# A change to a kernel

A Trainium2 kernel in raw Bass. Each change is traced through the code before it is run; then its result is given, and at the end why.

## The inputs

The reference program's inputs, by name, type and shape:

~~~text
L0_attn_x: float32 [1, 2048, 128]
L0_attn_Wd_q_w: float32 [128, 64]
L0_attn_Wd_q_b: float32 [64]
L0_attn_Wu_q_w: float32 [64, 128]
L0_attn_Wu_q_b: float32 [128]
L0_attn_Wq_r_w: float32 [64, 128]
L0_attn_Wq_r_b: float32 [128]
L0_attn_Wk_r_w: float32 [128, 128]
L0_attn_Wk_r_b: float32 [128]
L0_attn_Wd_kv_w: float32 [128, 64]
L0_attn_Wd_kv_b: float32 [64]
L0_attn_Wu_k_w: float32 [64, 128]
L0_attn_Wu_k_b: float32 [128]
L0_attn_Wu_v_w: float32 [64, 128]
L0_attn_Wu_v_b: float32 [128]
L0_attn_Wo_w: float32 [128, 128]
L0_attn_Wo_b: float32 [128]
L0_ffn_Wr: float32 [128, 9]
L0_ffn_Wg: float32 [9, 128, 352]
L0_ffn_Wu: float32 [9, 128, 352]
L0_ffn_Wd: float32 [9, 352, 128]
~~~

## The kernel

This version passes the check below. Parts that the changes do not touch are left out, as marked.

~~~python
from contextlib import ExitStack
import numpy as np
import concourse.bass as bass
from concourse import mybir
F32 = mybir.dt.float32
F16 = mybir.dt.float16
BF16 = mybir.dt.bfloat16
I32 = mybir.dt.int32
ALU = mybir.AluOpType
ACT = mybir.ActivationFunctionType
AX = mybir.AxisListType
P = 128
T = 2048
D = 128
NT = T // P
E = 9
F = 352
K2 = 2
SLOT_TILES = (K2 * T + E * (P - 1)) // P
FCH = [(0, 128), (128, 128), (256, 96)]
HC = len(FCH)
LN_EPS = 1e-5
# ... lines 23 to 28 stand in the diff
ROPE_BASE = 10000.0
SCORE_SCALE = float(1.0 / np.sqrt(np.float32(H + 64 + DQ)))
CH = 512
NC = T // CH
PARTS = 3
ROWS = PARTS * PARTS * HD
SHIFT_ROW = ROWS
KR = 96
SLOTS = 3
GB = 3
AW = {n: i for i, n in enumerate(["ct", "uq", "qr", "qrs", "uk", "kr", "krs", "uv", "wo"])}
AB = {n: i for i, n in enumerate(["ct", "uq", "qr", "qrs", "uk", "kr", "krs"])}
CONST_COLS = {}
_at = 0
for _n, _w in [("ident", P), ("lower", P), ("ones", P), ("iota", P), ("emark", E), ("jramp", SLOT_TILES),
# ... lines 44 to 63 left out
    head = (p[:, None] // HD == np.arange(H)[None, :])
# ... lines 65 to 89 left out
def macaron_block(nc, ins, const, rope_cos, rope_sin, attn_w, attn_b, attn_rows, out):
    with ExitStack() as ctx:
        def sb(name, shape, dt):
            return ctx.enter_context(nc.sbuf_tensor(name, shape, dt))
        def sem(name):
            return ctx.enter_context(nc.semaphore(name))
        def dram(name, shape, dt):
            return nc.dram_tensor(name, shape, dt, kind="Internal").ap()
        cst = sb("cst", [P, CONST_W], F32)
        X = sb("X", [P, NT, D], F32)
        XN = sb("XN", [P, NT, D], F32)
        XNT = sb("XNT", [P, T], F32)
# ... lines 102 to 105 left out
        mv = sb("mv", [P, NT, 2], F32)
        var = sb("var", [P, NT], F32)
        rstd = sb("rstd", [P, NT], F32)
        newt = sb("newt", [P, NT], F32)
        lower_b = sb("lower_b", [P, P], BF16)
        ones_b = sb("ones_b", [P, P], BF16)
        slot_h = sb("slot_h", [P, P, K2 * NT], F16)
# ... lines 113 to 123 stand in the diff
        top = sb("top", [P, K2, NT], F32)
        first = sb("first", [P, K2, NT], F32)
        both = sb("both", [P, NT, E], BF16)
# ... lines 127 to 146 left out
        yt = sb("yt", [P, RING, D], F32)
# ... lines 148 to 154 stand in the diff
        aw = sb("aw", [P, len(AW), D], F32)
# ... lines 156 to 158 left out
        ct = sb("ct", [P, T], F32)
        parts = wcur[:, :, :, :].rearrange("p b g n -> p (b g n)").bitcast(BF16).rearrange("p (b a n) -> p b a n", b=2, a=PARTS)
        V = sb("V", [P, NT, D], F32)
# ... lines 162 to 167 stand in the diff
        largest = sb("largest", [1, 1], F32)
        safe = sb("safe", [1, 1], I32)
        smax = sb("smax", [P, 2, P], F32)
# ... lines 171 to 183 stand in the diff
            a, w = CONST_COLS[name]
            return cst[:, a:a + w]
        ident = c("ident")
        const_in = sem("const_in")
        x_in = [sem(f"x_in{q}") for q in range(4)]
        denom_done = sem("denom_done")
# ... lines 190 to 192 left out
        vstep = sem("vstep")
        class LnSems:
# ... lines 195 to 201 stand in the diff
            def __init__(self, n):
                self.ln = LnSems(n)
                self.xn_out = sem(f"{n}_xn_out")
                self.logits = sem(f"{n}_logits")
# ... lines 206 to 223 left out
                self.y_ps = sem(f"{n}_y_ps")
# ... lines 225 to 231 stand in the diff
        aw_in = sem("aw_in")
        ct_ps = sem("ct_ps")
        ct_done = sem("ct_done")
        rot_ps = sem("rot_ps")
        lin_ps = sem("lin_ps")
        mixed = sem("mixed")
# ... lines 238 to 243 stand in the diff
        norms = sem("norms")
        parts_out = [sem(f"parts_out{b}") for b in range(2)]
        v_ps = sem("v_ps")
        v_done = sem("v_done")
        pads = sem("pads")
# ... lines 249 to 251 left out
        const_rows = sem("const_rows")
# ... lines 253 to 257 left out
        m_step = sem("m_step")
# ... lines 259 to 270 stand in the diff
        a_Tc = sem("a_Tc")
        proj = sem("proj")
        x_attn = sem("x_attn")
        out_done = sem("out_done")
        vcount = [0]
        def chain(dve, inst):
# ... lines 277 to 285 stand in the diff
                last = nc.vector.bn_aggr(mv[:, i, :], stats[:, i, :])
            chain(dve, last)
            chain(dve, nc.vector.tensor_scalar(var[:, :], mv[:, :, 1], LN_EPS, None, ALU.add))
            nc.vector.tensor_copy(newt[:, :], var[:, :]).then_inc(s.var, 1)
            dve.wait_ge(s.sd, 1)
            chain(dve, nc.vector.reciprocal(rstd[:, :], newt[:, :]))
# ... lines 292 to 313 stand in the diff
                    behind(g - 1)
            if behind:
                behind(3)
        def bc(ap, shape):
# ... lines 318 to 326 stand in the diff
                chain(dve, nc.vector.tensor_reduce(first[:, k, :], tmpE[:, k], AX.X, ALU.min))
# ... lines 328 to 334 stand in the diff
            chain(dve, nc.vector.tensor_reduce(tot[:, :], PS[:, 4, 0:NT * E].rearrange("p (i e) -> p e i", e=E), AX.X, ALU.add))
# ... lines 336 to 356 left out
            for g in range(K2):
                q = slice(g * NT, (g + 1) * NT)
                nc.vector.tensor_tensor(OB[:, :, q], slot_h[:, :, q], bc(place_h[:, 1:2, q], [P, P, NT]), ALU.is_equal).then_inc(s.onehot, 1)
            chain(dve, nc.vector.tensor_tensor(passed[:, :, :], bc(tend[:, :].unsqueeze(1), [P, SLOT_TILES, E]),
                                               bc(c("jramp").unsqueeze(2), [P, SLOT_TILES, E]), ALU.is_le))
            chain(dve, nc.vector.tensor_reduce(texp[:, :], passed[:, :, :], AX.X, ALU.add))
# ... lines 363 to 372 stand in the diff
            dve.wait_ge(s.exp2, 1)
# ... lines 374 to 376 left out
            nc.vector.tensor_tensor(wts[:, 1, :], wts[:, 1, :], wts[:, 0, :], ALU.mult).then_inc(s.wts, 1)
        def route_scalar(act, s):
            act.wait_ge(s.top2, 1)
            nc.scalar.activation(wts[:, 1, :], wts[:, 1, :], ACT.Exp).then_inc(s.exp2, 1)
            act.wait_ge(pads, 1)
            nc.scalar.activation(warm[:, :], warm[:, :], ACT.Silu)
# ... lines 383 to 388 left out
        def route_tensor(pe, s):
# ... lines 390 to 397 left out
            for q in range(n):
                k = q // NT
                if q % NT == 0:
                    pe.wait_ge(s.onehot, k + 1)
# ... lines 402 to 407 stand in the diff
                                  skip_runtime_bounds_check_because="the offset was clamped to the last expert's")
        def tile_transpose_x(pe, s, j, r):
            pe.wait_ge(s.xg[r % RING], (j - r % RING) * (16 // RING) + 16)
            nc.tensor.transpose(PS[:, 0, 0:P], xg[:, r % RING, :], ident).then_inc(s.xgT_ps, 1)
# ... lines 412 to 497 left out
        def experts_gpsimd(pool, s, f):
# ... lines 499 to 512 left out
            for j in range(SLOT_TILES):
                if j + RING < SLOT_TILES:
# ... lines 515 to 521 stand in the diff
            yv = y_dram[f].rearrange("(k p i) d -> p k i d", k=K2, i=NT)
            for q in range(4):
                for k in range(K2):
                    sp.dma_start(Y[:, k, 4 * q:4 * q + 4, :], yv[:, 1 - k, 4 * q:4 * q + 4, :]).then_inc(s.y_in[q], 16)
# ... lines 526 to 532 left out
        def combine_vector(dve, s, q):
            dve.wait_ge(s.wts, 1)
# ... lines 535 to 594 stand in the diff
                act.wait_ge(ct_ps, c_ + 1)
                nc.scalar.activation(ct[:, c_ * CH:(c_ + 1) * CH], PS[:, 2, :], ACT.Identity, bias=ab[:, AB["ct"]:AB["ct"] + 1]).then_inc(ct_done, 1)
            compressed(0)
# ... lines 598 to 611 stand in the diff
            dve.wait_ge(rope_in, 32)
            def third(u):
                dve.wait_ge(part1, u + 1)
                nc.vector.tensor_tensor(parts[:, u % 2, 2, :], temp[:, REST, u % 2, :], parts[:, u % 2, 1, :], ALU.subtract).then_inc(part2, 1)
            for u in range(UNITS):
                c_, b = u // 2, u % 2
                cols = slice(c_ * CH, (c_ + 1) * CH)
                rot, rots, lin = ((3, 4, 5), (6, 7, 0))[b]
                names = (("kr", "krs", "uk"), ("qr", "qrs", "uq"))[b]
                bias = [ab[:, AB[n]:AB[n] + 1] for n in names]
                dve.wait_ge(rot_ps, u + 1)
                if u >= 2:
                    dve.wait_ge(full_q, u - 1)
# ... lines 625 to 637 stand in the diff
            dve.wait_ge(nmax_T, 1)
            chain(dve, nc.vector.tensor_reduce(nrow[:, :], PS[0:1, 2, 0:P].rearrange("p (c m) -> p m c", m=2 * H), AX.X, ALU.max))
            chain(dve, nc.vector.tensor_tensor(bound[:, :], nrow[:, 0:H], nrow[:, H:], ALU.mult))
            chain(dve, nc.vector.tensor_reduce(largest[:, :], bound[:, :], AX.X, ALU.max))
# ... lines 642 to 656 stand in the diff
                    pool.wait_ge(square, u - 1)
                nc.gpsimd.tensor_tensor(temp[:, FULL, b, :], temp[:, T1, b, :], temp[:, T2, b, :], ALU.add).then_inc(full_q, 1)
                pool.wait_ge(part0, u + 1)
                if u >= 2:
# ... lines 661 to 675 stand in the diff
                                  skip_runtime_bounds_check_because="a comparison's result")
# ... lines 677 to 703 left out
        def maxima_vector(dve):
# ... lines 705 to 712 left out
            nc.vector.tensor_scalar(snext[:, :, :], PS[:, 0, 0:2 * P].rearrange("p (b n) -> p b n", b=2), -1.0, None, ALU.mult).then_inc(m_step, 1)
            for a in range(PARTS):
# ... lines 715 to 717 left out
                nc.vector.tensor_tensor(snext[:, :, :], snext[:, :, :], sparts[:, a, :, :], ALU.subtract).then_inc(m_step, 1)
# ... lines 719 to 725 stand in the diff
                             ones_b[0:PARTS, :].unsqueeze(1).to_broadcast([PARTS, NT, P])).then_inc(const_rows, 16)
            sp.dma_start(shift_dram.rearrange("a h (i n) -> (a h) i n", n=P),
# ... lines 728 to 740 stand in the diff
            with sp.Fori(1, H // SLOTS) as n:
# ... lines 742 to 749 left out
        def attention_tensor(pe):
            def scores(u0, v, half):
# ... lines 752 to 762 stand in the diff
                for k in range(2):
# ... lines 764 to 766 left out
            def values(u0, v):
                fixed = isinstance(u0, int)
# ... lines 769 to 771 left out
                if kt == 0:
                    hh = (u0 // NT if fixed else u0 * SLOTS) + v // NT
                    pe.wait_ge(head_v, hh + 1)
                    if not (fixed and hh == 0):
                        pe.wait_ge(o_copied, hh)
                pe.wait_ge(exped, U * 2 + 2)
                for q in range(NC):
# ... lines 779 to 804 stand in the diff
            scores(0, 0, 0)
# ... lines 806 to 812 left out
            last = (H // SLOTS) * BODY
# ... lines 814 to 820 stand in the diff
                U = (u0 if fixed else u0 * BODY) + v
                for half in range(2):
                    g = 2 * v + half
                    act.wait_ge(score, U * 2 + (half + 1))
# ... lines 825 to 836 left out
        def attention_vector(dve):
            def head_values(h, r):
                if not (isinstance(h, int) and h < SLOTS):
                    dve.wait_ge(pv, (h - SLOTS + 1) * NT)
                cols = slice(HD * h, HD * h + HD) if isinstance(h, int) else bass.ds(h * HD, HD)
                nc.vector.tensor_copy(vslot[:, r, :, 0:HD], V[:, :, cols]).then_inc(head_v, 1)
# ... lines 843 to 860 stand in the diff
                maxima_vector(dve)
# ... lines 862 to 887 left out
        def project(pe, g):
            pe.wait_ge(a_Tc, g + 1)
# ... lines 890 to 906 stand in the diff
        @block.sync
        def _(sp):
            for q in range(4):
                sp.dma_start(X[:, 4 * q:4 * q + 4, :], x_rows[:, 4 * q:4 * q + 4, :]).then_inc(x_in[q], 16)
# ... lines 911 to 916 left out
            ffn_sync(sp, S[0], 0)
# ... lines 918 to 924 stand in the diff
        def _(dve):
# ... lines 926 to 956 stand in the diff
            prepare_scalar(act)
# ... lines 958 to 961 left out
            experts_scalar(act, S[1])
# ... lines 963 to 988 stand in the diff
    nc = bacc.Bacc("TRN2", target_bir_lowering=False, num_devices=1)
# ... lines 990 to 994 left out
    weights, biases, rows = pack_attention({n: a for n, a in inputs.items() if n.startswith("L0_attn_") and n != "L0_attn_x"})
# ... lines 996 to 1000 left out
~~~

## The check

Each version is built for the chip and then run in the instruction-level simulator with its race detector on. The run must end, and the outputs must be finite and agree with the reference within bounds. A version can fail by a data race, a semaphore race, a deadlock, NaN or inf, wrong values, a read of memory that it has not written, or a refusal by the build. The simulator fills memory that was never written with NaN and refuses most reads of bytes that still belong to an earlier tile.

## Change 1, to the kernel above

~~~diff
--- before.py
+++ after.py
@@ -23,6 +23,7 @@
 SCORE_SAFE = 60.0
 RING = 4
 NO_ROW = K2 * T
+POOL_TILES = (3, 7, 11)
 H = 16
 HD = 8
 DQ = 64
@@ -113,11 +114,11 @@
         tile_h = sb("tile_h", [P, SLOT_TILES, K2 * NT], F16)
         token_h = sb("token_h", [P, K2 * NT], F16)
         place_h = sb("place_h", [P, 2, K2 * NT], F16)
-        row_0 = sb("row_0", [P, SLOT_TILES], F32)
         row_any = sb("row_any", [P, SLOT_TILES], F32)
         row_1st = sb("row_1st", [P, SLOT_TILES], F32)
         row_none = sb("row_none", [P, SLOT_TILES], F32)
         warm = sb("warm", [P, 1], F32)
+        zeros_b = sb("zeros_b", [P, CH], BF16)
         L = sb("L", [P, NT, E], F32)
         tmpE = sb("tmpE", [P, K2, NT, E], F32)
         pick = sb("pick", [P, K2, NT, E], F32)
@@ -148,7 +149,7 @@
         shared = sb("shared", [P, SLOTS * T], F32)
         Y = shared[:, 0:K2 * T].rearrange("p (k i d) -> p k i d", k=K2, d=D)
         OB = shared[:, K2 * T:].bitcast(F16).rearrange("p (q n) -> p q n", q=P)
-        temp = shared[:, 0:10 * CH].rearrange("p (a b n) -> p a b n", a=5, b=2)
+        temp = shared[:, 0:8 * CH].rearrange("p (a b n) -> p a b n", a=4, b=2)
         EXP = shared[:, :].rearrange("p (b n) -> p b n", n=T)
         cosT = sb("cosT", [P, T], F32)
         sinT = sb("sinT", [P, T], F32)
@@ -162,6 +163,8 @@
         qslot = sb("qslot", [P, SLOTS, T], BF16)
         kslot = sb("kslot", [P, SLOTS, T], BF16)
         vslot = sb("vslot", [P, SLOTS, NT, 32], F32)
+        square_b = sb("square_b", [P, 2, CH], BF16)
+        hsum_b = sb("hsum_b", [P, 2 * 32], BF16)
         nmax = sb("nmax", [P, 1], F32)
         nrow = sb("nrow", [1, 2 * H], F32)
         bound = sb("bound", [1, H], F32)
@@ -171,13 +174,14 @@
         snext = sb("snext", [P, 2, P], F32)
         sparts = sb("sparts", [P, PARTS, 2, P], BF16)
         zeros48 = sb("zeros48", [PARTS * H, P], BF16)
-        Osb = sb("Osb", [P, CH], F32)
-        denom = sb("denom", [P, 4, 4], F32)
+        Oq = sb("Oq", [P, CH], F32)
+        denom = sb("denom", [P, NT], F32)
         A = XN
         AT = XNT
         PS = ctx.enter_context(nc.psum_tensor("PS", [P, 8, CH], F32))
         xn_dram = [dram(f"xn_dram{f}", [T, D], F32) for f in range(2)]
-        qk_dram = [dram(f"qk_dram{n}", [PARTS, P, T], BF16) for n in range(2)]
+        k_dram = dram("k_dram", [P, PARTS, T], BF16)
+        q_dram = dram("q_dram", [H, PARTS, HD, T], BF16)
         shift_dram = dram("shift_dram", [PARTS, H, T], BF16)
         y_dram = [dram(f"y_dram{f}", [K2 * T, D], F32) for f in range(2)]
         def c(name):
@@ -195,7 +199,9 @@
             def __init__(self, n):
                 self.var = sem(f"{n}_var")
                 self.sd = sem(f"{n}_sd")
+                self.rstd = sem(f"{n}_rstd")
                 self.xn = sem(f"{n}_xn")
+                self.xn4 = sem(f"{n}_xn4")
                 self.T = sem(f"{n}_T")
                 self.xnT = sem(f"{n}_xnT")
         class FfnSems:
@@ -225,7 +231,9 @@
                 self.y = sem(f"{n}_y")
                 self.y_out = [sem(f"{n}_y_out{s}") for s in range(RING)]
                 self.y_in = [sem(f"{n}_y_in{q}") for q in range(4)]
+                self.x1 = sem(f"{n}_x1")
                 self.xq = sem(f"{n}_xq")
+                self.xq3 = sem(f"{n}_xq3")
         S = [FfnSems("f0"), FfnSems("f1")]
         aln = LnSems("ln_a")
         rope_in = sem("rope_in")
@@ -238,6 +246,8 @@
         full_q = sem("full_q")
         part0 = sem("part0")
         rest1 = sem("rest1")
+        full_last = sem("full_last")
+        rest_last = sem("rest_last")
         part1 = sem("part1")
         part2 = sem("part2")
         square = sem("square")
@@ -259,12 +269,13 @@
         m_shift = sem("m_shift")
         m_out = sem("m_out")
         head_in = [sem(f"head_in{r}") for r in range(SLOTS)]
+        first_q = sem("first_q")
+        first_k = sem("first_k")
         head_v = sem("head_v")
         score = sem("score")
         exped = sem("exped")
         pv = sem("pv")
         o_copied = sem("o_copied")
-        o_T = sem("o_T")
         o_norm = sem("o_norm")
         bias_o = sem("bias_o")
         a_T = sem("a_T")
@@ -277,9 +288,9 @@
             inst.then_inc(vstep, 1)
             vcount[0] += 1
             dve.wait_ge(vstep, vcount[0])
-        def layernorm_vector(dve, s, x_ready):
-            for i in range(NT):
-                x_ready(i)
+        def layernorm_vector(dve, s, x_ready, order=range(NT)):
+            for n, i in enumerate(order):
+                x_ready(n)
                 last = nc.vector.bn_stats(stats[:, i, :], X[:, i, :])
             chain(dve, last)
             for i in range(NT):
@@ -292,22 +303,35 @@
             chain(dve, nc.vector.tensor_tensor(newt[:, :], rstd[:, :], rstd[:, :], ALU.mult))
             chain(dve, nc.vector.tensor_tensor(newt[:, :], newt[:, :], var[:, :], ALU.mult))
             chain(dve, nc.vector.tensor_scalar(newt[:, :], newt[:, :], -0.5, 1.5, ALU.mult, ALU.add))
-            chain(dve, nc.vector.tensor_tensor(rstd[:, :], rstd[:, :], newt[:, :], ALU.mult))
+            nc.vector.tensor_tensor(rstd[:, :], rstd[:, :], newt[:, :], ALU.mult).then_inc(s.rstd, 1)
+            dve.wait_ge(s.rstd, 1)
             for i in range(NT):
-                nc.vector.tensor_scalar(XN[:, i, :], X[:, i, :], mv[:, i, 0:1], rstd[:, i:i + 1],
-                                        ALU.subtract, ALU.mult).then_inc(s.xn, 1)
+                if i not in POOL_TILES:
+                    nc.vector.tensor_scalar(XN[:, i, :], X[:, i, :], mv[:, i, 0:1], rstd[:, i:i + 1],
+                                            ALU.subtract, ALU.mult).then_inc(s.xn, 1)
+        def layernorm_gpsimd(pool, s):
+            pool.wait_ge(s.rstd, 1)
+            for i in POOL_TILES:
+                nc.gpsimd.tensor_scalar(XN[:, i, :], X[:, i, :], mv[:, i, 0:1], rstd[:, i:i + 1],
+                                        ALU.subtract, ALU.mult).then_inc(s.xn4, 1)
         def layernorm_scalar(act, s):
             act.wait_ge(s.var, 1)
             nc.scalar.activation(newt[:, :], newt[:, :], ACT.Sqrt).then_inc(s.sd, 1)
             for g in range(4):
                 act.wait_ge(s.T, g + 1)
                 nc.scalar.copy(XNT[:, g * CH:(g + 1) * CH], PS[:, g % 2, :]).then_inc(s.xnT, 1)
+        def keep_warm(count, bank=7):
+            for _ in range(count):
+                nc.tensor.matmul(PS[:, bank, :], zeros_b[:, 0:P], zeros_b[:, :], start=True, stop=True)
         def layernorm_tensor(pe, s, behind=None):
             for g in range(4):
                 if g >= 2:
                     pe.wait_ge(s.xnT, g - 1)
                 for k in range(4):
-                    pe.wait_ge(s.xn, 4 * g + k + 1)
+                    if 4 * g + k in POOL_TILES:
+                        pe.wait_ge(s.xn4, g + 1)
+                    else:
+                        pe.wait_ge(s.xn, 3 * g + k + 1)
                     last = nc.tensor.transpose(PS[:, g % 2, k * P:(k + 1) * P], XN[:, 4 * g + k, :], ident)
                 last.then_inc(s.T, 1)
                 if behind and g >= 1:
@@ -318,9 +342,9 @@
             return ap.to_broadcast(shape)
         def route_vector(dve, s):
             dve.wait_ge(s.logits, 1)
-            chain(dve, nc.vector.tensor_copy(L[:, :, :], PS[:, 2, 0:NT * E].rearrange("p (i e) -> p i e", e=E)))
-            src = L[:, :, :]
+            logits = PS[:, 2, 0:NT * E].rearrange("p (i e) -> p i e", e=E)
             for k in range(K2):
+                src = (logits, L[:, :, :])[k]
                 chain(dve, nc.vector.tensor_reduce(top[:, k, :], src, AX.X, ALU.max))
                 chain(dve, nc.vector.tensor_tensor(tmpE[:, k], src, bc(top[:, k, :].unsqueeze(2), [P, NT, E]), ALU.is_equal))
                 chain(dve, nc.vector.tensor_tensor(tmpE[:, k], tmpE[:, k], bc(c("emark").unsqueeze(1), [P, NT, E]), ALU.mult))
@@ -328,7 +352,7 @@
                 chain(dve, nc.vector.tensor_tensor(pick[:, k], bc(c("emark").unsqueeze(1), [P, NT, E]),
                                                    bc(first[:, k, :].unsqueeze(2), [P, NT, E]), ALU.is_equal))
                 if k == 0:
-                    chain(dve, nc.vector.scalar_tensor_tensor(L[:, :, :], pick[:, 0], -3.0e38, L[:, :, :], ALU.mult, ALU.add))
+                    chain(dve, nc.vector.scalar_tensor_tensor(L[:, :, :], pick[:, 0], -3.0e38, logits, ALU.mult, ALU.add))
             nc.vector.tensor_tensor(both[:, :, :], pick[:, 0], pick[:, 1], ALU.add).then_inc(s.both, 1)
             nc.vector.tensor_tensor(wts[:, 1, :], top[:, 1, :], top[:, 0, :], ALU.subtract).then_inc(s.top2, 1)
             dve.wait_ge(s.ranks, 1)
@@ -363,10 +387,10 @@
             nc.vector.tensor_scalar(woff[:, 0, :], texp[:, :], float(E - 1), float(2 * F), ALU.min, ALU.mult)
             nc.vector.tensor_scalar(woff[:, 1, :], texp[:, :], float(E - 1), float(3 * D), ALU.min, ALU.mult).then_inc(s.woff, 1)
             dve.wait_ge(s.slots, 1)
-            chain(dve, nc.vector.tensor_copy(row_0[:, :], PS[:, 5, 0:SLOT_TILES]))
-            chain(dve, nc.vector.tensor_tensor(row_any[:, :], PS[:, 5, SLOT_TILES:2 * SLOT_TILES], row_0[:, :], ALU.add))
+            row_0 = PS[:, 5, 0:SLOT_TILES]
+            chain(dve, nc.vector.tensor_reduce(row_any[:, :], PS[:, 5, 0:K2 * SLOT_TILES].rearrange("p (k t) -> p t k", k=K2), AX.X, ALU.add))
             nc.vector.tensor_scalar(idx[:, 0, :], row_any[:, :], -1.0, 0.0, ALU.add, ALU.max).then_inc(s.idx, 1)
-            nc.vector.tensor_scalar(row_1st[:, :], row_0[:, :], 0.0, float(T), ALU.is_gt, ALU.mult)
+            nc.vector.tensor_scalar(row_1st[:, :], row_0, 0.0, float(T), ALU.is_gt, ALU.mult)
             chain(dve, nc.vector.tensor_scalar(row_none[:, :], row_any[:, :], 0.0, float(NO_ROW + 1), ALU.is_equal, ALU.mult))
             chain(dve, nc.vector.tensor_tensor(row_1st[:, :], row_1st[:, :], row_any[:, :], ALU.add))
             nc.vector.scalar_tensor_tensor(idx[:, 1, :], row_none[:, :], -1.0, row_1st[:, :], ALU.add, ALU.add).then_inc(s.idx, 1)
@@ -402,6 +426,7 @@
                 last = nc.tensor.matmul(PS[:, 5, k * SLOT_TILES:(k + 1) * SLOT_TILES], OB[:, :, q], OA[:, :, q],
                                         start=(q % NT == 0), stop=(q % NT == NT - 1))
             last.then_inc(s.slots, 1)
+            keep_warm(11)
         def load_offset(engine, which, j):
             return nc.values_load(woff[0:1, which, j:j + 1] if isinstance(j, int) else woff[0:1, which, bass.ds(j, 1)],
                                   engines=[engine], min_val=0, max_val=(E - 1) * (2 * F, 3 * D)[which],
@@ -515,7 +540,8 @@
                     gather(j + RING)
                 scatter(j)
         def ffn_sync(sp, s, f):
-            sp.wait_ge(s.ln.xn, NT)
+            sp.wait_ge(s.ln.xn, NT - len(POOL_TILES))
+            sp.wait_ge(s.ln.xn4, len(POOL_TILES))
             sp.dma_start(xn_dram[f].rearrange("(p i) d -> p i d", i=NT), XN[:, :, :]).then_inc(s.xn_out, 16)
             for r in range(RING):
                 sp.wait_ge(s.y_out[r], 16 * SLOT_TILES // RING)
@@ -535,60 +561,91 @@
             dve.wait_ge(s.y_in[q], 32)
             for i in range(4 * q, 4 * q + 4):
                 last = nc.vector.scalar_tensor_tensor(X[:, i, :], Y[:, 0, i, :], wts[:, 0, i:i + 1], X[:, i, :], ALU.mult, ALU.add)
-            dve.wait_ge(s.z, q + 1)
-            chain(dve, last)
-            nc.vector.tensor_tensor(X[:, 4 * q:4 * q + 4, :], X[:, 4 * q:4 * q + 4, :], Y[:, 1, 4 * q:4 * q + 4, :], ALU.add).then_inc(s.xq, 1)
-        def ahead(dve, update, done):
+            if q < 3:
+                last.then_inc(s.x1, 1)
+            else:
+                dve.wait_ge(s.z, 4)
+                chain(dve, last)
+                nc.vector.tensor_tensor(X[:, 12:16, :], X[:, 12:16, :], Y[:, 1, 12:16, :], ALU.add).then_inc(s.xq3, 1)
+        def x_updated(eng, s, q):
+            if q < 3:
+                eng.wait_ge(s.xq, q + 1)
+            else:
+                eng.wait_ge(s.xq3, 1)
+        def combine_gpsimd(pool, s):
+            for q in range(3):
+                pool.wait_ge(s.z, q + 1)
+                pool.wait_ge(s.x1, q + 1)
+                nc.gpsimd.tensor_tensor(X[:, 4 * q:4 * q + 4, :], X[:, 4 * q:4 * q + 4, :], Y[:, 1, 4 * q:4 * q + 4, :], ALU.add).then_inc(s.xq, 1)
+        def ahead(dve, update, wait_done):
             def x_ready(i):
                 if i % 4 == 0:
                     if i == 0:
                         update(0)
                     if i // 4 + 1 < 4:
                         update(i // 4 + 1)
-                    dve.wait_ge(done, i // 4 + 1)
+                    wait_done(i // 4)
             return x_ready
         UNITS = 2 * NC
-        T1, T2, FULL, REST, SQ = range(5)
+        T1, T2, FULL, REST = range(4)
+        def prepare_product(bank, w, rhs):
+            return nc.tensor.matmul(PS[:, bank, :], aw[:, AW[w], :], rhs, start=True, stop=True)
+        def prepare_first(pe, g):
+            if g == 0:
+                pe.wait_ge(aw_in, 64)
+                pe.wait_ge(aln.xnT, 1)
+                prepare_product(2, "ct", XNT[:, 0:CH]).then_inc(ct_ps, 1)
+                prepare_product(3, "kr", XNT[:, 0:CH])
+            elif g == 1:
+                prepare_product(4, "krs", XNT[:, 0:CH]).then_inc(rot_ps, 1)
         def prepare_tensor(pe):
-            def mm(bank, w, rhs):
-                return nc.tensor.matmul(PS[:, bank, :], aw[:, AW[w], :], rhs, start=True, stop=True)
+            mm = prepare_product
+            def values_product(c_):
+                for i in range(4 * c_, 4 * c_ + 4):
+                    last = nc.tensor.matmul(PS[:, 2, i % 4 * P:(i % 4 + 1) * P], ct[:, i * P:(i + 1) * P], aw[:, AW["uv"], :],
+                                            start=True, stop=True)
+                last.then_inc(v_ps, 1)
             def norm(u):
                 c_, half = u // 2, u % 2
                 pe.wait_ge(square, u + 1)
-                hs = c("hsum")[:, 32 * half:32 * half + 32]
-                nc.tensor.matmul(PS[32 * c_:32 * c_ + 32, 1, :], hs, temp[:, SQ, u % 2, :],
+                hs = hsum_b[:, 32 * half:32 * half + 32]
+                nc.tensor.matmul(PS[32 * c_:32 * c_ + 32, 1, :], hs, square_b[:, u % 2, :],
                                  start=(half == 0), stop=(half == 1)).then_inc(norms, 1)
-            pe.wait_ge(aw_in, 64)
-            pe.wait_ge(aln.xnT, NC)
-            mm(2, "ct", XNT[:, 0:CH]).then_inc(ct_ps, 1)
             for c_ in range(NC):
                 cols = slice(c_ * CH, (c_ + 1) * CH)
                 if c_ >= 1:
                     pe.wait_ge(mixed, 2 * c_ - 1)
-                mm(3, "kr", XNT[:, cols])
-                mm(4, "krs", XNT[:, cols]).then_inc(rot_ps, 1)
+                    mm(3, "kr", XNT[:, cols])
+                    mm(4, "krs", XNT[:, cols]).then_inc(rot_ps, 1)
                 pe.wait_ge(ct_done, c_ + 1)
                 mm(5, "uk", ct[:, cols]).then_inc(lin_ps, 1)
-                for i in range(4):
-                    last = nc.tensor.matmul(PS[:, 2, i * P:(i + 1) * P], ct[:, c_ * CH + i * P:c_ * CH + (i + 1) * P], aw[:, AW["uv"], :],
-                                            start=True, stop=True)
-                last.then_inc(v_ps, 1)
+                if c_ < NC - 1:
+                    values_product(c_)
                 if c_ >= 1:
                     pe.wait_ge(mixed, 2 * c_)
+                else:
+                    pe.wait_ge(aln.xnT, NC)
                 mm(6, "qr", ct[:, cols])
                 mm(7, "qrs", ct[:, cols]).then_inc(rot_ps, 1)
                 mm(0, "uq", ct[:, cols]).then_inc(lin_ps, 1)
+                if c_ == NC - 1:
+                    values_product(c_)
                 if c_ + 1 < NC:
                     pe.wait_ge(v_done, c_ + 1)
                     mm(2, "ct", XNT[:, (c_ + 1) * CH:(c_ + 2) * CH]).then_inc(ct_ps, 1)
                 if c_ >= 1:
                     norm(2 * c_ - 2)
                     norm(2 * c_ - 1)
+            pe.wait_ge(mixed, UNITS - 1)
+            keep_warm(4, 4)
             norm(UNITS - 2)
+            keep_warm(8, 4)
             norm(UNITS - 1)
+            keep_warm(10, 4)
             pe.wait_ge(nmax_done, 1)
             pe.wait_ge(v_done, NC)
             nc.tensor.transpose(PS[0:1, 2, 0:P], nmax[:, :], ident).then_inc(nmax_T, 1)
+            keep_warm(8, 4)
         def prepare_scalar(act):
             act.wait_ge(aw_in, 64)
             def compressed(c_):
@@ -598,14 +655,20 @@
             for u in range(UNITS):
                 if u % 2 == 1 and u // 2 + 1 < NC:
                     compressed(u // 2 + 1)
-                act.wait_ge(full_q, u + 1)
+                if u < UNITS - 1:
+                    act.wait_ge(full_q, u + 1)
+                else:
+                    act.wait_ge(full_last, 1)
                 if u >= 2:
-                    act.wait_ge(parts_out[u % 2], 16 * (u // 2))
+                    act.wait_ge(parts_out[u % 2], (16, 16 * PARTS)[u % 2] * (u // 2))
                 nc.scalar.copy(parts[:, u % 2, 0, :], temp[:, FULL, u % 2, :]).then_inc(part0, 1)
                 if u >= 2:
                     act.wait_ge(norms, u - 1)
-                nc.scalar.activation(temp[:, SQ, u % 2, :], temp[:, FULL, u % 2, :], ACT.Square).then_inc(square, 1)
-                act.wait_ge(rest1, u + 1)
+                nc.scalar.activation(square_b[:, u % 2, :], temp[:, FULL, u % 2, :], ACT.Square).then_inc(square, 1)
+                if u < UNITS - 1:
+                    act.wait_ge(rest1, u + 1)
+                else:
+                    act.wait_ge(rest_last, 1)
                 nc.scalar.copy(parts[:, u % 2, 1, :], temp[:, REST, u % 2, :]).then_inc(part1, 1)
         def prepare_vector(dve):
             dve.wait_ge(aw_in, 64)
@@ -625,13 +688,20 @@
                 chain(dve, nc.vector.scalar_tensor_tensor(temp[:, T1, b, :], PS[:, rot, :], bias[0], cosT[:, cols], ALU.add, ALU.mult))
                 nc.vector.scalar_tensor_tensor(temp[:, T2, b, :], PS[:, rots, :], bias[1], sinT[:, cols], ALU.add, ALU.mult)
                 dve.wait_ge(lin_ps, u + 1)
-                nc.vector.scalar_tensor_tensor(temp[:, T1, b, :], PS[:, lin, :], bias[2], temp[:, T1, b, :], ALU.add, ALU.add).then_inc(mixed, 1)
-                if b == 0:
+                last = nc.vector.scalar_tensor_tensor(temp[:, T1, b, :], PS[:, lin, :], bias[2], temp[:, T1, b, :], ALU.add, ALU.add)
+                last.then_inc(mixed, 1)
+                if u == UNITS - 1:
+                    dve.wait_ge(mixed, UNITS)
+                    dve.wait_ge(square, u - 1)
+                    nc.vector.tensor_tensor(temp[:, FULL, b, :], temp[:, T1, b, :], temp[:, T2, b, :], ALU.add).then_inc(full_last, 1)
+                if b == (1 if c_ == NC - 1 else 0):
                     dve.wait_ge(v_ps, c_ + 1)
                     nc.vector.tensor_tensor(V[:, 4 * c_:4 * c_ + 4, :], PS[:, 2, :].rearrange("p (i d) -> p i d", d=D),
                                             bc(bv_rows[:, :].unsqueeze(1), [P, 4, D]), ALU.add).then_inc(v_done, 1)
                 if u >= 1:
                     third(u - 1)
+            dve.wait_ge(part0, UNITS)
+            nc.vector.tensor_tensor(temp[:, REST, 1, :], temp[:, FULL, 1, :], parts[:, 1, 0, :], ALU.subtract).then_inc(rest_last, 1)
             third(UNITS - 1)
             dve.wait_ge(norms, UNITS)
             nc.vector.tensor_reduce(nmax[:, :], PS[:, 1, :], AX.X, ALU.max).then_inc(nmax_done, 1)
@@ -642,15 +712,16 @@
             nc.vector.tensor_scalar(safe[:, :], largest[:, :], (SCORE_SAFE / SCORE_SCALE) ** 2, None, ALU.is_le).then_inc(safe_done, 1)
         def pads_gpsimd(pool):
             nc.gpsimd.memset(warm[:, :], 0.0)
+            nc.gpsimd.memset(zeros_b[:, :].bitcast(F32), 0.0).then_inc(pads, 1)
             nc.gpsimd.memset(vslot[:, :, :, :], 0.0).then_inc(pads, 1)
             nc.gpsimd.memset(zeros48[:, :].bitcast(F32), 0.0).then_inc(pads, 1)
-            pool.wait_ge(pads, 2)
+            pool.wait_ge(pads, 3)
             nc.gpsimd.memset(qslot[64:P, :, :].bitcast(F32), 0.0)
             nc.gpsimd.memset(kslot[64:P, :, :].bitcast(F32), 0.0).then_inc(pads, 1)
-            pool.wait_ge(pads, 3)
+            pool.wait_ge(pads, 4)
             nc.gpsimd.memset(vslot[:, :, :, HD:HD + 1], 1.0).then_inc(pads, 1)
         def prepare_gpsimd(pool):
-            for u in range(UNITS):
+            for u in range(UNITS - 1):
                 b = u % 2
                 pool.wait_ge(mixed, u + 1)
                 if u >= 2:
@@ -661,15 +732,20 @@
                     pool.wait_ge(part2, u - 1)
                 nc.gpsimd.tensor_tensor(temp[:, REST, b, :], temp[:, FULL, b, :], parts[:, b, 0, :], ALU.subtract).then_inc(rest1, 1)
         def load_head(sp, h, r, done):
+            load_k(sp, h, r, slice(0, T), done)
+            load_q(sp, h, r, slice(0, T), done)
+        def load_k(sp, h, r, cols, done):
             rows = slice(HD * h, HD * h + HD) if isinstance(h, int) else bass.ds(h * HD, HD)
-            for i in range(PARTS):
-                to = slice(PARTS * HD * i, PARTS * HD * (i + 1))
-                sp.dma_start(kslot[to, r, :], qk_dram[0][:, rows, :]).then_inc(done, 16)
-                sp.dma_start(qslot[to, r, :], qk_dram[1][i:i + 1, rows, :].to_broadcast([PARTS, HD, T])).then_inc(done, 16)
+            k = k_dram[rows, :, cols].rearrange("d j n -> (d j) n").unsqueeze(0)
+            sp.dma_start(kslot[0:ROWS, r, cols], k.to_broadcast([PARTS, HD * PARTS, cols.stop - cols.start])).then_inc(done, 16)
+        def load_q(sp, h, r, cols, done):
+            head = slice(h, h + 1) if isinstance(h, int) else bass.ds(h, 1)
+            q = q_dram[head, :, :, cols].rearrange("h i d n -> (h i d) n").unsqueeze(1)
+            sp.dma_start(qslot[0:ROWS, r, cols], q.to_broadcast([PARTS * HD, PARTS, cols.stop - cols.start])).then_inc(done, 16)
         def load_shift(sp, h, r, done):
             src = shift_dram[:, h, :] if isinstance(h, int) else shift_dram[:, bass.ds(h, 1), :].rearrange("a h n -> a (h n)")
             sp.dma_start(qslot[SHIFT_ROW:SHIFT_ROW + PARTS, r, :], src).then_inc(done, 16)
-        HEAD_DMAS = 2 * PARTS
+        HEAD_DMAS = 2
         def unbounded(engine_type, eng, ready):
             eng.wait_ge(ready, 1)
             flag = nc.values_load(safe[0:1, 0:1], engines=[engine_type], min_val=0, max_val=1,
@@ -719,7 +795,8 @@
             dve.wait_ge(m_step, 2 * PARTS + 1)
             nc.vector.tensor_copy(nmax[:, :], nmax[:, :]).then_inc(m_shift, 1)
         def attention_sync(sp):
-            sp.wait_ge(pads, 3)
+            early, tail = slice(0, (NC - 1) * CH), slice((NC - 1) * CH, T)
+            sp.wait_ge(pads, 4)
             sp.wait_ge(consts_cast, 1)
             for r in range(SLOTS):
                 sp.dma_start(kslot[SHIFT_ROW:SHIFT_ROW + PARTS, r, :].rearrange("a (i n) -> a i n", n=P),
@@ -728,13 +805,28 @@
                          zeros48[:, :].unsqueeze(1).to_broadcast([PARTS * H, NT, P])).then_inc(const_rows, 16)
             for u in range(UNITS):
                 c_, b = u // 2, u % 2
-                sp.wait_ge(part2, u + 1)
-                sp.dma_start(qk_dram[b][:, :, c_ * CH:(c_ + 1) * CH].rearrange("a p n -> p a n"), parts[:, b, :, :]).then_inc(parts_out[b], 16)
+                cols = slice(c_ * CH, (c_ + 1) * CH)
+                if b == 0:
+                    if c_ == NC - 1:
+                        sp.wait_ge(const_rows, 16 * (SLOTS + 1))
+                        sp.wait_ge(parts_out[0], 16 * (NC - 1))
+                        load_k(sp, 0, 0, early, head_in[0])
+                        sp.wait_ge(parts_out[1], 16 * PARTS * (NC - 1))
+                        load_q(sp, 0, 0, early, head_in[0])
+                    sp.wait_ge(part2, u + 1)
+                    sp.dma_start(k_dram[:, :, cols], parts[:, b, :, :]).then_inc(parts_out[b], 16)
+                else:
+                    last = c_ == NC - 1
+                    for a, done in enumerate((part0, part1, part2)):
+                        sp.wait_ge(done, u + 1)
+                        if last:
+                            sp.dma_start(qslot[PARTS * HD * a:PARTS * HD * (a + 1), 0, cols],
+                                         parts[0:HD, b, a:a + 1, :].to_broadcast([HD, PARTS, CH])).then_inc(first_q, 16)
+                        sp.dma_start(q_dram[:, a, :, cols], parts[:, b, a, :]).then_inc(parts_out[b], 16)
+            sp.wait_ge(parts_out[1], 16 * PARTS * NC)
             sp.wait_ge(parts_out[0], 16 * NC)
-            sp.wait_ge(parts_out[1], 16 * NC)
-            sp.wait_ge(const_rows, 16 * (SLOTS + 1))
-            for h in range(SLOTS - 1):
-                load_head(sp, h, h, head_in[h])
+            load_k(sp, 0, 0, tail, first_k)
+            load_head(sp, 1, 1, head_in[1])
             with unbounded(mybir.EngineType.SP, sp, safe_done):
                 maxima_sync(sp)
             load_head(sp, SLOTS - 1, SLOTS - 1, head_in[SLOTS - 1])
@@ -752,11 +844,15 @@
                 h, kt, r = v // NT, v % NT, (v // NT) % SLOTS
                 g = 2 * v + half
                 fixed = isinstance(u0, int)
+                if fixed and u0 + v == (NC - 1) * CH // P and half == 0:
+                    pe.wait_ge(first_k, 16)
                 if kt == 0 and half == 0:
                     before = (u0 // BODY if fixed else u0) + v // BODY
                     pe.wait_ge(head_in[r], before * (16 * HEAD_DMAS) + 16 * HEAD_DMAS)
                     if not (fixed and before == 0):
                         pe.wait_ge(shift_in[r], before * 16)
+                    elif r == 0:
+                        pe.wait_ge(first_q, 16 * PARTS)
                 G = (2 * u0 if fixed else u0 * (2 * BODY)) + g
                 if not (fixed and G < GB):
                     pe.wait_ge(exped, G - GB + 1)
@@ -779,26 +875,15 @@
                     last = nc.tensor.matmul(PS[32 * q:32 * q + 32, 6, :], vslot[:, r, kt, :], EXP[:, v % SLOTS, q * CH:(q + 1) * CH],
                                             start=(kt == 0), stop=(kt == NT - 1))
                 last.then_inc(pv, 1)
-            def transpose_out(u0, v):
-                fixed = isinstance(u0, int)
-                hh = (u0 // NT if fixed else u0 * SLOTS) + v // NT
-                pe.wait_ge(o_copied, hh + 1)
-                if not (fixed and hh == 0):
-                    pe.wait_ge(o_norm, hh)
-                for k in range(4):
-                    last = nc.tensor.transpose(PS[:, 7, k * P:(k + 1) * P], Osb[:, k * P:(k + 1) * P], ident)
-                last.then_inc(o_T, 1)
             def step(u0, v, left=2):
                 if left >= 1:
                     scores(u0, v + 1, 1)
                 if not (isinstance(u0, int) and u0 + v == 0):
                     values(u0, v - 1)
-                if v % NT == 3 and not (isinstance(u0, int) and u0 + v < NT):
-                    transpose_out(u0, v - NT)
                 if left >= 2:
                     scores(u0, v + 2, 0)
             pe.wait_ge(v_done, 4)
-            pe.wait_ge(pads, 4)
+            pe.wait_ge(pads, 5)
             pe.wait_ge(const_rows, 16 * (SLOTS + 1))
             with unbounded(mybir.EngineType.PE, pe, safe_done):
                 maxima_tensor(pe)
@@ -814,7 +899,6 @@
             for v in range(NT):
                 step(last, v, left=NT - 1 - v)
             values(last, NT - 1)
-            transpose_out(last, 0)
         def attention_scalar(act):
             def exps(u0, v):
                 fixed = isinstance(u0, int)
@@ -843,18 +927,17 @@
             def finish(h):
                 dve.wait_ge(pv, (h + 1) * NT)
                 if not (isinstance(h, int) and h == 0):
-                    dve.wait_ge(o_T, h)
-                nc.vector.tensor_copy(Osb[:, :], PS[:, 6, :]).then_inc(o_copied, 1)
+                    dve.wait_ge(o_norm, h)
+                nc.vector.transpose(Oq[:, :], PS[:, 6, :]).then_inc(o_copied, 1)
             def divide(h):
                 cols = slice(HD * h, HD * h + HD) if isinstance(h, int) else bass.ds(h * HD, HD)
-                t = PS[:, 7, :].rearrange("p (s c m) -> p s c m", s=4, m=32)
-                dve.wait_ge(o_T, h + 1)
-                nc.vector.reciprocal(denom[:, :, :], t[:, :, :, HD]).then_inc(denom_done, 1)
+                t = Oq[:, :].rearrange("p (c m) -> p c m", m=32)
+                dve.wait_ge(o_copied, h + 1)
+                nc.vector.reciprocal(denom[:, :], t[:, :, HD]).then_inc(denom_done, 1)
                 dve.wait_ge(denom_done, h + 1)
-                nc.vector.tensor_tensor(A[:, :, cols].rearrange("p (c s) d -> p s c d", s=4), t[:, :, :, 0:HD],
-                                        bc(denom[:, :, :].unsqueeze(3), [P, 4, 4, HD]), ALU.mult).then_inc(o_norm, 1)
+                nc.vector.tensor_tensor(A[:, :, cols], t[:, :, 0:HD], bc(denom[:, :].unsqueeze(2), [P, NT, HD]), ALU.mult).then_inc(o_norm, 1)
             dve.wait_ge(v_done, 4)
-            dve.wait_ge(pads, 4)
+            dve.wait_ge(pads, 5)
             for h in range(SLOTS):
                 head_values(h, h)
             with unbounded(mybir.EngineType.DVE, dve, safe_done):
@@ -890,17 +973,18 @@
             if g >= 2:
                 pe.wait_ge(x_attn, g - 1)
             for k in range(4):
-                i = 4 * g + k
+                i = 4 * k + g
                 last = nc.tensor.matmul(PS[:, 2 + g % 2, k * P:(k + 1) * P], AT[:, i * P:(i + 1) * P], aw[:, AW["wo"], :], start=True, stop=True)
             last.then_inc(proj, 1)
         def project_scalar(act):
             for g in range(4):
                 act.wait_ge(a_T, g + 1)
-                nc.scalar.copy(AT[:, g * CH:(g + 1) * CH], PS[:, g % 2, :]).then_inc(a_Tc, 1)
+                nc.scalar.copy(AT[:, :].rearrange("p (q c t) -> p c q t", q=4, t=32)[:, 4 * g:4 * g + 4],
+                               PS[:, g % 2, :].rearrange("p (c q t) -> p c q t", c=4, t=32)).then_inc(a_Tc, 1)
         def project_vector(dve, g):
             dve.wait_ge(proj, g + 1)
-            nc.vector.tensor_tensor(X[:, 4 * g:4 * g + 4, :], PS[:, 2 + g % 2, :].rearrange("p (i d) -> p i d", d=D),
-                                    X[:, 4 * g:4 * g + 4, :], ALU.add).then_inc(x_attn, 1)
+            x = X[:, :, :].rearrange("p (k g) d -> p g k d", g=4)[:, g]
+            nc.vector.tensor_tensor(x, PS[:, 2 + g % 2, :].rearrange("p (i d) -> p i d", d=D), x, ALU.add).then_inc(x_attn, 1)
         x_rows = ins["L0_attn_x"][0].rearrange("(p i) d -> p i d", i=NT)
         out_rows = out[0].rearrange("(p i) d -> p i d", i=NT)
         block = ctx.enter_context(nc.Block())
@@ -918,7 +1002,7 @@
             attention_sync(sp)
             ffn_sync(sp, S[1], 1)
             for q in range(4):
-                sp.wait_ge(S[1].xq, q + 1)
+                x_updated(sp, S[1], q)
                 sp.dma_start(out_rows[:, 4 * q:4 * q + 4, :], X[:, 4 * q:4 * q + 4, :]).then_inc(out_done, 16)
             sp.wait_ge(out_done, 64)
         @block.vector
@@ -926,31 +1010,33 @@
             layernorm_vector(dve, S[0].ln, lambda i: dve.wait_ge(x_in[i // 4], 16) if i % 4 == 0 else None)
             dve.wait_ge(const_in, 16)
             nc.vector.tensor_copy(lower_b[:, :], c("lower"))
+            nc.vector.tensor_copy(hsum_b[:, :], c("hsum"))
             nc.vector.tensor_copy(ones_b[:, :], c("ones")).then_inc(consts_cast, 1)
             nc.vector.tensor_copy(token_h[:, :], c("token1"))
             nc.vector.tensor_copy(slot_h[:, :, :], bc(c("iota").unsqueeze(2), [P, P, K2 * NT]))
             chain(dve, nc.vector.tensor_copy(tile_h[:, :, :], bc(c("jramp").unsqueeze(2), [P, SLOT_TILES, K2 * NT])))
             route_vector(dve, S[0])
             experts_vector(dve, S[0])
-            layernorm_vector(dve, aln, ahead(dve, lambda q: combine_vector(dve, S[0], q), S[0].xq))
+            layernorm_vector(dve, aln, ahead(dve, lambda q: combine_vector(dve, S[0], q), lambda q: x_updated(dve, S[0], q)))
             prepare_vector(dve)
             attention_vector(dve)
             dve.wait_ge(bias_o, 1)
-            layernorm_vector(dve, S[1].ln, ahead(dve, lambda g: project_vector(dve, g), x_attn))
+            layernorm_vector(dve, S[1].ln, ahead(dve, lambda g: project_vector(dve, g), lambda g: dve.wait_ge(x_attn, g + 1)),
+                             [4 * k + g for g in range(4) for k in range(4)])
             route_vector(dve, S[1])
             experts_vector(dve, S[1])
             for q in range(4):
                 combine_vector(dve, S[1], q)
         @block.scalar
         def _(act):
+            layernorm_scalar(act, S[0].ln)
+            route_scalar(act, S[0])
             act.dma_start(cosT[:, :], rope_cos).then_inc(rope_in, 16)
             act.dma_start(sinT[:, :], rope_sin).then_inc(rope_in, 16)
             act.dma_start(aw[:, :, :], attn_w).then_inc(aw_in, 16)
             act.dma_start(ab[:, :], attn_b).then_inc(aw_in, 16)
             act.dma_start(bv_rows[:, :], attn_rows[0:1, :].to_broadcast([P, D])).then_inc(aw_in, 16)
             act.dma_start(bo_rows[:, :], attn_rows[1:2, :].to_broadcast([P, D])).then_inc(aw_in, 16)
-            layernorm_scalar(act, S[0].ln)
-            route_scalar(act, S[0])
             experts_scalar(act, S[0])
             combine_scalar(act, S[0])
             layernorm_scalar(act, aln)
@@ -963,26 +1049,37 @@
             combine_scalar(act, S[1])
         @block.tensor
         def _(pe):
+            pe.wait_ge(pads, 2)
+            pe.wait_ge(x_in[3], 16)
+            keep_warm(9)
             pe.wait_ge(const_in, 16)
             pe.wait_ge(wr_in, 16)
             layernorm_tensor(pe, S[0].ln, lambda g: route_logits(pe, S[0], g))
             route_tensor(pe, S[0])
             experts_tensor(pe, S[0])
-            layernorm_tensor(pe, aln)
+            pe.wait_ge(S[0].xq, 3)
+            keep_warm(22)
+            layernorm_tensor(pe, aln, lambda g: prepare_first(pe, g))
             prepare_tensor(pe)
             attention_tensor(pe)
             project_tensor(pe)
+            keep_warm(28)
             layernorm_tensor(pe, S[1].ln, lambda g: route_logits(pe, S[1], g))
             route_tensor(pe, S[1])
             experts_tensor(pe, S[1])
         @block.gpsimd
         def _(pool):
             pads_gpsimd(pool)
+            layernorm_gpsimd(pool, S[0].ln)
             experts_gpsimd(pool, S[0], 0)
+            combine_gpsimd(pool, S[0])
+            layernorm_gpsimd(pool, aln)
             prepare_gpsimd(pool)
-            pool.wait_ge(aln.xn, NT)
+            pool.wait_ge(aln.xn, NT - len(POOL_TILES))
             nc.gpsimd.tensor_tensor(X[:, :, :], X[:, :, :], bc(bo_rows[:, :].unsqueeze(1), [P, NT, D]), ALU.add).then_inc(bias_o, 1)
+            layernorm_gpsimd(pool, S[1].ln)
             experts_gpsimd(pool, S[1], 1)
+            combine_gpsimd(pool, S[1])
 def kernel(**inputs):
     import concourse.bacc as bacc
     from concourse.bass_utils import run_bass_kernel_spmd
~~~

### Trace

1. Inventory, in diff order.
- POOL_TILES added; row_0 leaves SBUF; zeros_b, square_b and hsum_b are new; temp drops from 5 to 4 planes.
- Osb becomes Oq and denom becomes [P, NT]; qk_dram becomes k_dram [P,3,T] and q_dram [16,3,8,T].
- New semaphores: rstd, xn4, x1, xq3, full_last, rest_last, first_q, first_k. o_T goes.
- Layernorm gives tiles 3, 7, 11 to GpSimd; keep_warm writes bank 7 or 4.
- Routing reads logits (bank 2) and row_0 (bank 5) in PSUM.
- Combine shares X between VectorE and GpSimd. Prepare starts behind layernorm, and unit 7 finishes on VectorE.
- pads gains one count; head loads become two DMAs, and head 0 is split.
- The output transpose moves to VectorE; projection is reordered; ACT loads move after routing.

2. Layernorm counts. VectorE increments `s.xn` for 13 tiles. PE waits `3 * g + k + 1`: g=0 gives 1,2,3; g=1, k=0 gives 4 (tiles 0,1,2,4); g=3 gives 10..13. Tiles 3, 7, 11 wait xn4 1, 2, 3, and tile 15 is not in the tuple. GpSimd reads mv and rstd after `pool.wait_ge(s.rstd, 1)`. The store waits 13 and 3, so it covers all sixteen.

3. pads. zeros_b gives 1, vslot 2, zeros48 3, q/kslot 4, ones 5. PE waits 2 before reading zeros_b, sync waits 4, and PE and VectorE wait 5 in attention. Each moved with its increment.

4. Does keep_warm hit a bank being read? Bank 7 at the start has no reader. The 22 matmuls after experts wait `S[0].xq` at 3; that needs x1, hence y_in, hence every y_out, so every expert result has left PSUM. After attention, scores use three pairs (0 to 5) and values use 6; outside the `unbounded` branch, bank 7 lost its only user in attention with transpose_out. In prepare, `pe.wait_ge(mixed, UNITS - 1)` is 7, and u=6 is bank 4's last reader. No overlap results.

5. Routing in PSUM. Each VectorE op takes one PSUM input (logits or row_0), which respects the one-PSUM-tensor limit the Trainium skill gives. Logits reads end before `s.both`, which PE needs for ranks. SLOT_TILES is 5239//128 = 40, so the reduce reads 80 columns as t by k=2, the same sum as before. Can experts overwrite bank 5 before row_1st reads it? `s.idx` at 1 releases the gather, while row_1st is the next VectorE instruction. Expert banks and the engine copying xgT are in lines left out; this stays a residual risk.

6. Combine. For q=0..2 VectorE increments x1, GpSimd waits z and x1 and increments xq; q=3 stays on VectorE with xq3. x_ready at n=0 runs update 0 and 1 then waits xq 1; n=8 runs update 3 then waits xq 3; n=12 waits xq3. update(3) waits z from ACT only, so no cycle forms. GpSimd's later read of X waits rstd.

7. Prepare. Group 0's callback fills banks 2 and 3 after xnT 1, group 1's fills 4 and raises rot_ps to 1; transposes use only 0 and 1. uq into bank 0 waits `aln.xnT, NC`. Does moving V for c=3 to u=7 cycle? values_product(3) follows uq with ct_done 4 already met, and VectorE then waits v_ps 4; PE's later norms need square, and the last two also stand behind `pe.wait_ge(mixed, UNITS - 1)`, which u=6 meets. It closes.

8. Unit 7. FULL[1] is overwritten by VectorE after square 6. GpSimd's REST read of unit 5 is also over: third(5) waited part1 6, and ACT's part1 waited rest1 6. Then part0 8, rest_last, part1 8, third(7) follow in order. GpSimd stops at u=6, and full_q and rest1 reach 7, which is all ACT asks for. VectorE's full_q wait at u=7 is 6.

9. parts_out. Slot 1 now takes 3×16 per unit: ACT at u=3 waits 48, u=7 waits 144. Slot 0 at u=6 waits 48. Every such wait is the full total issued so far, so no partial DMA count can satisfy it early.

10. Row layout. k rows are i*24 + d*3 + j, from (d j) repeated three times outside. q rows are (i*8+d)*3 + rep. Row by row this is q_i[d] times k_j[d], all nine pairs, 72 rows; SHIFT_ROW stays 72. The direct q write, `parts[0:HD, b, a:a+1, :].to_broadcast([HD, PARTS, CH])`, lands at 24a + 3d + rep, the same rows. The old code already loaded 24 rows from [3, 8, T], so differing dim splits are accepted.

11. Head 0. Early k waits parts_out[0] 48, early q 144, so head_in[0] reaches 32 = 16*HEAD_DMAS. first_q reaches 48 and is awaited at the first score. first_k is awaited at u0+v == 12, half 0, exactly column 1536, the first tail column. Rows 64 to 71 come after the pads 4 wait. EXP overwrites temp only after first_q, hence after part2 8.

12. VectorE transpose. Bank 6 holds [32q+m, 32c+t] for token column 512q+32c+t. Blockwise 32×32 transposition gives Oq[32q+t, 32c+m], so A[:, c] holds it. All 32 rows per quadrant are written since vslot is padded. finish(h) waits o_norm h before overwriting Oq. The loop that calls finish and divide is left out.

13. Projection. project_scalar writes AT at 512q+32c+t for c=4g..4g+3, the original column. Tile i=4k+g covers q=k, c=4g..4g+3, just what a_Tc g+1 supplies. X is updated at tiles 4k+g, and layernorm's order list visits those same four after x_attn g+1. Consistent.

14. Remaining. square_b in bf16 only slightly perturbs the safe bound; hsum_b is written long before norm. aw and rope loads are still awaited by aw_in and rope_in. New SBUF is about 3 KiB against 160 bytes removed; the total cannot be formed.

15. Weighing. No printed line yields a fault. The riskiest new access is the row_0 read in bank 5 after `s.idx`, whose closing line is not printed. The riskiest printed one is VectorE writing FULL[1], closed by `dve.wait_ge(square, u - 1)` with third(5). The forecast is a pass.

Verdict before the run: it passes the check (chance of passing: 77 in 100).

### Result

The version passed the check.

## Why change 1 passed

A near version failed with a data race:

~~~text
PsumBankConflict: PSUM bank conflict (core 0): DVE READ(PS) and the earlier PE WRITE(PS) both use PSUM bank 7, partitions 0-31, and nothing orders them: the earlier instruction is PE instruction #580 and engine DVE is only synchronized with PE instructions through #569.
Prior Instruction I-3491 :  PE Matmult out=[dt.float32@PS_set+3584:[[4096, 128], [1, 512]]] in=[dt.bfloat16@zeros_b_set:[[512, 128], [1, 512]], dt.bfloat16@zeros_b_set:[[512, 128], [1, 128]]] start_tensor_calc=True stop_tensor_calc=True tile_size=(128, 128) tile_position=(0, 0) 
[cut]
~~~

From that version to this one (the hunks that bear on the fault; 13 others are left out):

~~~diff
--- before.py
+++ after.py
@@ -38,5 +38,4 @@
 SLOTS = 3
 GB = 3
-WARM = (9, 8, 12, 22, 4, 8, 10, 4)
 AW = {n: i for i, n in enumerate(["ct", "uq", "qr", "qrs", "uk", "kr", "krs", "uv", "wo"])}
 AB = {n: i for i, n in enumerate(["ct", "uq", "qr", "qrs", "uk", "kr", "krs"])}
@@ -323,7 +321,7 @@
                 act.wait_ge(s.T, g + 1)
                 nc.scalar.copy(XNT[:, g * CH:(g + 1) * CH], PS[:, g % 2, :]).then_inc(s.xnT, 1)
-        def keep_warm(count):
+        def keep_warm(count, bank=7):
             for _ in range(count):
-                nc.tensor.matmul(PS[:, 7, :], zeros_b[:, 0:P], zeros_b[:, :], start=True, stop=True)
+                nc.tensor.matmul(PS[:, bank, :], zeros_b[:, 0:P], zeros_b[:, :], start=True, stop=True)
         def layernorm_tensor(pe, s, behind=None):
             for g in range(4):
@@ -639,13 +637,14 @@
                     norm(2 * c_ - 2)
                     norm(2 * c_ - 1)
-            keep_warm(WARM[4])
+            pe.wait_ge(mixed, UNITS - 1)
+            keep_warm(4, 4)
             norm(UNITS - 2)
-            keep_warm(WARM[5])
+            keep_warm(8, 4)
             norm(UNITS - 1)
-            keep_warm(WARM[6])
+            keep_warm(10, 4)
             pe.wait_ge(nmax_done, 1)
             pe.wait_ge(v_done, NC)
             nc.tensor.transpose(PS[0:1, 2, 0:P], nmax[:, :], ident).then_inc(nmax_T, 1)
-            keep_warm(WARM[7])
+            keep_warm(8, 4)
         def prepare_scalar(act):
             act.wait_ge(aw_in, 64)
~~~

The easiest place to break is the filler matmuls in `prepare_tensor`. At u=7 VectorE reads bank 7 (`rots` in `(6, 7, 0)`) after `dve.wait_ge(rot_ps, u + 1)`; its `lin_ps` wait comes only after that read. PE meanwhile issues `uq`, `values_product(3)` and two norms, which need only earlier squares, and then the fillers.

The near version ran `keep_warm(WARM[4])`, four matmuls, into bank 7 there. The message names a `zeros_b` write at `PS_set+3584`, which is 7 × 512, against a VectorE read. Counting matmuls after `qrs` gives one `uq`, four value products, two norms and four fillers, eleven in all. That equals 580 − 569, so the pair is very likely the fourth filler and the u=7 `qrs` read, with VectorE synchronized only through `qrs`.

The passing version uses `keep_warm(4, 4)` behind `pe.wait_ge(mixed, UNITS - 1)`. Bank 4's last VectorE reader is u=6, whose later `mixed` increment is the seventh, so the wait covers that read. The later fillers in bank 4 follow on PE.

The deciding rule is the Trainium skill's: two engines on one PSUM bank and quadrant must be ordered. The message applies it.

On a chip. No chip run of this version is shown, and a pass in the simulator leaves that open.

The trace in hindsight. The forecast was right. Step 4 decided it: `mixed` at 7 and "u=6 is bank 4's last reader" are both correct on recount. It did not say that u=7 reads bank 7, which is why bank 7 could not serve behind that same wait. Step 5's doubt about `row_0` in bank 5, and the end of the output loop in step 12, rested on left-out lines; the pass settles them for the simulator only. Step 4 also left `keep_warm(11)` into bank 7 after routing untested against the left-out expert banks, and step 6's source of `z` is not printed.

To carry over. When filler matmuls are added to a kernel, list the last reader on another engine of the bank they write, at that point of the schedule, and find the PE wait that covers that read.
